# A change to a kernel

A Trainium2 kernel in Tile. Each change is traced through the code before it is run; then its result is given, and at the end why.

## The inputs

From the reference program:

~~~python
kernel_name = 'mk_adj_resnorm_d2_adj_512_7a4ee6'
def setup_inputs(seed: int = 0):
    np.random.seed(seed)
    _w = jnp.asarray
    def _rec_inputs():
        import jax
        import jax.numpy as jnp
        _gk = jax.random.key(seed)
        x = -0.0002928 + 1 * jax.random.normal(jax.random.fold_in(_gk, 1), (128, 128, 512), jnp.float32)
        _a = jax.random.bernoulli(jax.random.fold_in(_gk, 2), 0.125, (128, 128))
        _af = _a.astype(jnp.float32)
        adj = _af
        return x, adj
    x, adj = _rec_inputs()
    def _L0_gnn_setup():
        import jax, jax.numpy as jnp
        import numpy as np
        B, N, D, H = (4, 2048, 512, 8)
        HD = D // H
        key = jax.random.key(seed)
        ks = jax.random.split(key, 10)
        x = jax.random.normal(ks[0], (B, N, D), dtype=jnp.float32)
        adj = (jax.random.uniform(ks[1], (N, N)) < 0.1).astype(jnp.float32)
        s = 1.0 / np.sqrt(D)
        Wq = jax.random.normal(ks[2], (D, D), dtype=jnp.float32) * s
        Wk = jax.random.normal(ks[3], (D, D), dtype=jnp.float32) * s
        Wv = jax.random.normal(ks[4], (D, D), dtype=jnp.float32) * s
        Wo = jax.random.normal(ks[5], (D, D), dtype=jnp.float32) * s
        bq = jnp.zeros((D,), jnp.float32)
        bk = jnp.zeros((D,), jnp.float32)
        bv = jnp.zeros((D,), jnp.float32)
        bo = jnp.zeros((D,), jnp.float32)
        return {'x': x, 'adj': adj, 'Wq': Wq, 'bq': bq, 'Wk': Wk, 'bk': bk, 'Wv': Wv, 'bv': bv, 'Wo': Wo, 'bo': bo}
    _L0_gnn_all = _L0_gnn_setup()
    _L0_gnn_in = {k: v for k, v in _L0_gnn_all.items() if k in ('Wq', 'bq', 'Wk', 'bk', 'Wv', 'bv', 'Wo', 'bo', )}
    del _L0_gnn_all
    def _L1_gnn_setup():
        import jax, jax.numpy as jnp
        import numpy as np
        ALPHA = 0.2
        key = jax.random.key(seed)
        k0, k1, k2, k3 = jax.random.split(key, 4)
        B, N, C, F = (64, 1024, 512, 512)
        x = jax.random.normal(k0, (B, N, C), dtype=jnp.float32)
        W = jax.random.normal(k1, (C, F), dtype=jnp.float32) * (1.414 / np.sqrt(C + F))
        a = jax.random.normal(k2, (2 * F, 1), dtype=jnp.float32) * (1.414 / np.sqrt(2 * F + 1))
        beta = jnp.ones((1,), dtype=jnp.float32)
        mask = (jax.random.uniform(k3, (N, N)) < 0.3).astype(jnp.float32)
        return {'x': x, 'W': W, 'a': a, 'beta': beta, 'mask': mask}
    _L1_gnn_all = _L1_gnn_setup()
    _L1_gnn_in = {k: v for k, v in _L1_gnn_all.items() if k in ('W', 'a', 'beta', )}
    del _L1_gnn_all
    return {
        "x": x,
        "adj": adj,
        "L0_gnn_Wq": _L0_gnn_in["Wq"],
        "L0_gnn_bq": _L0_gnn_in["bq"],
        "L0_gnn_Wk": _L0_gnn_in["Wk"],
        "L0_gnn_bk": _L0_gnn_in["bk"],
        "L0_gnn_Wv": _L0_gnn_in["Wv"],
        "L0_gnn_bv": _L0_gnn_in["bv"],
        "L0_gnn_Wo": _L0_gnn_in["Wo"],
        "L0_gnn_bo": _L0_gnn_in["bo"],
        "L1_gnn_W": _L1_gnn_in["W"],
        "L1_gnn_a": _L1_gnn_in["a"],
        "L1_gnn_beta": _L1_gnn_in["beta"],
    }
~~~

## The kernel

This version passes the check below.

~~~python
from contextlib import ExitStack
import concourse.bass as bass
import concourse.tile as tile
from concourse import mybir
from concourse.masks import make_identity
from concourse._compat import with_exitstack
F32 = mybir.dt.float32
AF = mybir.ActivationFunctionType
ALU = mybir.AluOpType
AX = mybir.AxisListType
P = 128
Q = 32
EPS = 1e-5
ALPHA = 0.2
NEG = 1000000000.0
STEP = 41.0
@with_exitstack
def gnn_two_layers(
    ctx: ExitStack,
    tc: tile.TileContext,
    x: bass.AP,
    adj: bass.AP,
    wq: bass.AP,
    bq: bass.AP,
    wk: bass.AP,
    bk: bass.AP,
    wv: bass.AP,
    bv: bass.AP,
    wo: bass.AP,
    bo: bass.AP,
    w1: bass.AP,
    a1: bass.AP,
    beta: bass.AP,
    out: bass.AP,
):
    nc = tc.nc
    B, N, D = x.shape
    H = 8
    HD = D // H
    NC = D // P
    HP = H // 2
    G = 2
    NG = B // G
    HF = D // 2
    SCALE = 1.0 / HD**0.5
    assert N == P and NC == 2 * G and HP == NC
    cpool = ctx.enter_context(tc.tile_pool(name="const", bufs=1))
    grp = ctx.enter_context(tc.tile_pool(name="grp", bufs=2))
    wk2 = ctx.enter_context(tc.tile_pool(name="wk2", bufs=2))
    st = ctx.enter_context(tc.tile_pool(name="st", bufs=3))
    ps_mm = ctx.enter_context(tc.tile_pool(name="ps_mm", bufs=4, space=bass.MemoryType.PSUM))
    ps_sc = ctx.enter_context(tc.tile_pool(name="ps_sc", bufs=2, space=bass.MemoryType.PSUM))
    scr = ctx.enter_context(tc.tile_pool(name="scr", bufs=4, space=bass.MemoryType.DRAM))
    def load_blocks(g):
        t = grp.tile([P, G, 4, P], F32, tag="xb", name=f"xblk_{g}", bufs=2)
        for a in range(4):
            nc.sync.dma_start(
                out=t[a * Q : (a + 1) * Q].rearrange("r t b d -> r (t b) d"),
                in_=x[g * G : (g + 1) * G, :, a * P : (a + 1) * P].rearrange(
                    "t (b r) d -> r (t b) d", r=Q
                ),
            )
        return t
    def load_x(b):
        t = wk2.tile([P, D], F32, tag="x", name=f"x_{b}", bufs=4)
        nc.sync.dma_start(out=t, in_=x[b])
        return t
    def turned(name):
        return cpool.tile([P, NC, D], F32, tag=name, name=name)
    def load_turned(t, src, cols):
        for a in range(4):
            nc.sync.dma_start(
                out=t[a * Q : (a + 1) * Q, :, cols],
                in_=src[a * P : (a + 1) * P, cols].rearrange("(m c) f -> c m f", c=Q),
            )
    def broadcast(pool, src, n, name):
        t = pool.tile([P, n], F32, tag=name, name=name)
        nc.scalar.dma_start(out=t, in_=src.rearrange("(o n) -> o n", o=1).broadcast_to([P, n]))
        return t
    def column(src, name):
        t = cpool.tile([P, NC], F32, tag=name, name=name)
        nc.scalar.dma_start(out=t, in_=src.rearrange("(c p) -> p c", p=P))
        return t
    wv_sb, wq_sb, wk_sb = turned("wv_sb"), turned("wq_sb"), turned("wk_sb")
    xblk = {0: load_blocks(0)}
    for half in range(2):
        cols = slice(half * HF, (half + 1) * HF)
        load_turned(wq_sb, wq, cols)
        load_turned(wk_sb, wk, cols)
        if half == 0:
            bq_c = column(bq, "bq_c")
            bk_c = column(bk, "bk_c")
    load_turned(wv_sb, wv, slice(0, D))
    adj_sb = cpool.tile([P, N], F32, tag="adj_sb", name="adj_sb")
    nc.scalar.dma_start(out=adj_sb, in_=adj)
    xblk[1] = load_blocks(1)
    xn = {b: load_x(b) for b in range(G)}
    bo_b = broadcast(cpool, bo, D, "bo_b")
    bv_c = column(bv, "bv_c")
    beta_b = broadcast(cpool, beta, 1, "beta_b")
    a_b = broadcast(grp, a1.rearrange("f o -> (f o)"), 2 * D, "xb0")
    wo_sb = cpool.tile([P, NC, D], F32, tag="wo_sb", name="wo_sb")
    nc.sync.dma_start(out=wo_sb, in_=wo.rearrange("(c p) f -> p c f", p=P))
    w1_sb = cpool.tile([P, NC, D], F32, tag="w1_sb", name="w1_sb")
    nc.sync.dma_start(out=w1_sb, in_=w1.rearrange("(c p) f -> p c f", p=P))
    ident = cpool.tile([P, P], F32, tag="ident", name="ident")
    make_identity(nc, ident)
    mhalf = cpool.tile([P, G], F32, tag="mhalf", name="mhalf")
    nc.gpsimd.memset(mhalf, -0.5)
    amask = cpool.tile([P, N], F32, tag="amask", name="amask")
    nc.vector.tensor_scalar(amask, adj_sb, 1.0, NEG, ALU.subtract, ALU.mult)
    beta_i = cpool.tile([P, P], F32, tag="beta_i", name="beta_i")
    nc.vector.tensor_scalar(beta_i, ident, beta_b, None, ALU.mult)
    wa_row = [cpool.tile([P, D], F32, tag=f"wa_row{j}", name=f"wa_row{j}") for j in range(2)]
    wa_col = cpool.tile([P, 2, NC], F32, tag="wa_col", name="wa_col")
    def wa_columns():
        for j in range(2):
            for c in range(NC):
                t = wk2.tile([P, D], F32, tag="u", name=f"wa_t_{j}_{c}")
                nc.vector.scalar_tensor_tensor(
                    t, w1_sb[:, c, :], 1.0, a_b[:, j * D : (j + 1) * D], ALU.mult, ALU.mult,
                    accum_out=wa_col[:, j, c : c + 1],
                )
    def wa_rows():
        for j in range(2):
            pt = ps_mm.tile([P, NC, P], F32, tag="mm", name=f"pwa_{j}")
            for c in range(NC):
                nc.tensor.transpose(
                    pt[:, c, :], wa_col[:, j, c : c + 1].broadcast_to([P, P]), ident
                )
            mean = st.tile([P, 1], F32, tag="wm", name=f"wa_mean_{j}")
            row = wa_row[j]
            nc.vector.tensor_copy(row, pt.rearrange("p c n -> p (c n)"))
            nc.vector.reduce_sum(mean, row, axis=AX.X)
            nc.vector.tensor_scalar(mean, mean, 1.0 / D, None, ALU.mult)
            nc.vector.tensor_scalar(row, row, mean, None, ALU.subtract)
    xT, qT, kT, pqk, vb, pv = {}, {}, {}, {}, {}, {}
    def turn_x(g, t):
        if t == 0:
            xT[g] = grp.tile([P, NC, G * N], F32, tag="xT", name=f"xT_{g}")
        nc.vector.transpose(
            xT[g][:, :, t * N : (t + 1) * N].rearrange("p m (b r) -> p b m r", r=Q),
            xblk[g][:, t].rearrange("p b (m c) -> p b m c", c=Q),
        )
    def qk_chunk(g, m, w_sb, name):
        if m % 2 == 0:
            pqk[name, m // 2] = ps_mm.tile([P, 2, G * N], F32, tag="mm", name=f"p{name}_{g}_{m}")
        for c in range(NC):
            nc.tensor.matmul(
                pqk[name, m // 2][:, m % 2, :], w_sb[:, c, m * P : (m + 1) * P], xT[g][:, c, :],
                start=(c == 0), stop=(c == NC - 1),
            )
    def qk_evict(g, m, tiles, b_c, name):
        if m == 0:
            tiles[g] = grp.tile([P, NC, G * N], F32, tag=name, name=f"{name}_{g}")
        bias = b_c[:, m : m + 2].rearrange("p (m o) -> p m o", o=1)
        nc.vector.tensor_tensor(
            tiles[g][:, m : m + 2, :], pqk[name, m // 2], bias.broadcast_to([P, 2, G * N]), ALU.add
        )
    def v_product(b):
        g, i = divmod(b, G)
        pv[b] = ps_mm.tile([P, D], F32, tag="mm", name=f"pv_{b}")
        for c in range(NC):
            nc.tensor.matmul(
                pv[b], xT[g][:, c, i * N : (i + 1) * N], wv_sb[:, c, :],
                start=(c == 0), stop=(c == NC - 1),
            )
    def v_evict(b):
        vb[b] = wk2.tile([P, D], F32, tag="v", name=f"v_{b}", bufs=4)
        nc.scalar.copy(vb[b], pv.pop(b))
    psc, s_t, nmax, rsum, rinv, sb, scr_t, ab, xr = {}, {}, {}, {}, {}, {}, {}, {}, {}
    def scores(b):
        g, i = divmod(b, G)
        psc[b] = ps_sc.tile([P, 2, HP, N], F32, tag="sc", name=f"psc_{b}")
        rows = slice(i * N, (i + 1) * N)
        for m in range(HP):
            for j in range(2):
                feats = slice(j * HD, (j + 1) * HD)
                nc.tensor.matmul(
                    psc[b][:, j, m, :], qT[g][feats, m, rows], kT[g][feats, m, rows],
                    start=True, stop=True,
                )
    def mask(b):
        s_t[b] = wk2.tile([P, H, N], F32, tag="s", name=f"s_{b}")
        nc.vector.scalar_tensor_tensor(
            s_t[b], psc.pop(b).rearrange("p j m n -> p (j m) n"), SCALE,
            amask.rearrange("p (o n) -> p o n", o=1).broadcast_to([P, H, N]),
            ALU.mult, ALU.add,
        )
    def row_max(b):
        nmax[b] = st.tile([P, H], F32, tag="nmax", name=f"nmax_{b}")
        nc.vector.tensor_reduce(nmax[b], s_t[b], AX.X, ALU.max, negate=True)
    def exps(b):
        rsum[b] = st.tile([P, H], F32, tag="rsum", name=f"rsum_{b}")
        for h in range(H):
            nc.scalar.activation(
                s_t[b][:, h, :], s_t[b][:, h, :], AF.Exp, bias=nmax[b][:, h : h + 1],
                accum_out=rsum[b][:, h : h + 1],
            )
    def row_inv(b):
        rinv[b] = st.tile([P, H], F32, tag="rinv", name=f"rinv_{b}")
        nc.vector.reciprocal(rinv[b], rsum.pop(b))
    def normalise(b):
        sb[b] = wk2.tile([P, 4, H, Q], F32, tag="sb", name=f"sb_{b}")
        s = s_t.pop(b)
        for h in range(H):
            nc.scalar.mul(
                sb[b][:, :, h, :], s[:, h, :].rearrange("p (b c) -> p b c", c=Q),
                rinv[b][:, h : h + 1],
            )
    def attn_write(b):
        scr_t[b] = scr.tile([P, 4, H * Q], F32, tag="scr", name=f"scr_{b}")
        nc.sync.dma_start(out=scr_t[b], in_=sb.pop(b).rearrange("p b h c -> p b (h c)"))
    def attn_read(b):
        ab[b] = wk2.tile([P, 4, H * Q], F32, tag="ab", name=f"ab_{b}")
        for n in range(4):
            nc.sync.dma_start(
                out=ab[b][n * Q : (n + 1) * Q],
                in_=scr_t[b][:, n, :].rearrange("(a r) e -> r a e", r=Q),
            )
    def residual(b):
        xr[b] = wk2.tile([P, D], F32, tag="xr", name=f"xr_{b}", bufs=4)
        nc.gpsimd.tensor_tensor(xr[b], xn.pop(b), bo_b, ALU.add)
    attnT, po, oT, pw, y, x1, stats, mv, ve, rstd, s12 = ({} for _ in range(11))
    def turn_attn(b, half):
        if half == 0:
            attnT[b] = wk2.tile([P, H, N], F32, tag="attnT", name=f"attnT_{b}")
        rows = slice(2 * half, 2 * half + 2)
        nc.vector.transpose(
            attnT[b].rearrange("p h (a r) -> p a h r", r=Q)[:, rows],
            ab[b].rearrange("p a (h c) -> p a h c", c=Q)[:, rows],
        )
    def attend(b):
        po[b] = ps_mm.tile([P, NC, N], F32, tag="mm", name=f"po_{b}")
        for m in range(HP):
            for j in range(2):
                h = 2 * m + j
                nc.tensor.matmul(
                    po[b][j * HD : (j + 1) * HD, m, :],
                    vb[b][:, h * HD : (h + 1) * HD],
                    attnT[b][:, j * HP + m, :],
                    start=True, stop=True,
                )
    def attend_evict(b):
        oT[b] = wk2.tile([P, NC, N], F32, tag="oT", name=f"oT_{b}")
        nc.vector.tensor_tensor(
            oT[b], po.pop(b),
            bv_c.rearrange("p (m o) -> p m o", o=1).broadcast_to([P, NC, N]), ALU.add,
        )
    def project(b):
        pw[b] = ps_mm.tile([P, D], F32, tag="mm", name=f"pw_{b}")
        for c in range(NC):
            nc.tensor.matmul(
                pw[b], oT[b][:, c, :], wo_sb[:, c, :], start=(c == 0), stop=(c == NC - 1)
            )
    def residual_sum(b):
        y[b] = wk2.tile([P, D], F32, tag="y", name=f"y_{b}")
        nc.vector.tensor_tensor(y[b], pw.pop(b), xr.pop(b), ALU.add)
    def bn_stats(src, b, name):
        stats[b] = st.tile([P, nc.vector.BN_STATS_DIM], F32, tag="stats", name=f"stats_{name}_{b}")
        nc.vector.bn_stats(stats[b], src[b])
    def bn_aggr(b, name):
        g, i = divmod(b, G)
        if i == 0:
            mv[name, g] = st.tile(
                [P, G, nc.vector.BN_AGGR_DIM], F32, tag=f"mv{name}", name=f"mv_{name}_{g}"
            )
        nc.vector.bn_aggr(mv[name, g][:, i, :], stats.pop(b))
    def add_eps(g, name):
        ve[name, g] = st.tile([P, G], F32, tag=f"ve{name}", name=f"ve_{name}_{g}")
        nc.vector.tensor_scalar(ve[name, g], mv[name, g][:, :, 1], EPS, None, ALU.add)
    def inv_std(g, name):
        rstd[name, g] = st.tile([P, G], F32, tag=f"rstd{name}", name=f"rstd_{name}_{g}")
        nc.gpsimd.tensor_tensor(rstd[name, g], ve.pop((name, g)), mhalf, ALU.pow)
    def row_product(b, j):
        g, i = divmod(b, G)
        if i == 0 and j == 0:
            s12[g] = st.tile([P, G, 2], F32, tag="s12", name=f"s12_{g}")
        z = wk2.tile([P, D], F32, tag="u", name=f"ya_{b}_{j}")
        nc.vector.scalar_tensor_tensor(
            z, y[b], 1.0, wa_row[j], ALU.mult, ALU.mult, accum_out=s12[g][:, i, j : j + 1]
        )
    def scale_s(g):
        s = st.tile([P, G, 2], F32, tag="s12n", name=f"s12n_{g}")
        r = rstd["c", g].rearrange("p (i o) -> p i o", o=1).broadcast_to([P, G, 2])
        nc.vector.tensor_tensor(s, s12[g], r, ALU.mult)
        s12[g] = s
    def norm_c(b):
        g, i = divmod(b, G)
        x1[b] = wk2.tile([P, D], F32, tag="x1", name=f"x1_{b}", bufs=4)
        nc.vector.tensor_scalar(
            x1[b], y.pop(b), mv["c", g][:, i, 0:1], rstd["c", g][:, i : i + 1],
            ALU.subtract, ALU.mult,
        )
    pb, ev, ee, emax, esum, einv, att, pat, attT = ({} for _ in range(9))
    def spread_s2(g):
        pb[g] = ps_mm.tile([P, G, N], F32, tag="mm", name=f"pb_{g}")
        for i in range(G):
            nc.tensor.transpose(pb[g][:, i, :], s12[g][:, i, 1:2].broadcast_to([P, P]), ident)
    def edge(g, i):
        if i == 0:
            ev[g] = wk2.tile([P, G, N], F32, tag="ev", name=f"ev_{g}")
        nc.vector.scalar_tensor_tensor(
            ev[g][:, i, :], pb[g][:, i, :], s12[g][:, i, 0:1], adj_sb, ALU.add, ALU.mult
        )
    def leaky(g):
        ee[g] = wk2.tile([P, G, N], F32, tag="ee", name=f"ee_{g}")
        nc.vector.scalar_tensor_tensor(ee[g], ev[g], ALPHA, ev[g], ALU.mult, ALU.max)
    def edge_max(g):
        emax[g] = st.tile([P, G], F32, tag="emax", name=f"emax_{g}")
        nc.vector.tensor_reduce(emax[g], ee[g], AX.X, ALU.max, negate=True)
    def edge_exp(g):
        esum[g] = st.tile([P, G], F32, tag="esum", name=f"esum_{g}")
        for i in range(G):
            nc.scalar.activation(
                ee[g][:, i, :], ee[g][:, i, :], AF.Exp, bias=emax[g][:, i : i + 1],
                accum_out=esum[g][:, i : i + 1],
            )
    def edge_inv(g):
        einv[g] = st.tile([P, G], F32, tag="einv", name=f"einv_{g}")
        nc.vector.reciprocal(einv[g], esum.pop(g))
    def weights(g, i):
        if i == 0:
            att[g] = wk2.tile([P, G, N], F32, tag="att", name=f"att_{g}")
        nc.vector.scalar_tensor_tensor(
            att[g][:, i, :], ee[g][:, i, :], einv[g][:, i : i + 1], beta_i, ALU.mult, ALU.add
        )
    def turn_weights(g):
        pat[g] = ps_mm.tile([P, G, N], F32, tag="mm", name=f"pat_{g}")
        for i in range(G):
            nc.tensor.transpose(pat[g][:, i, :], att[g][:, i, :], ident)
    def weights_evict(g):
        attT[g] = wk2.tile([P, G, N], F32, tag="attT", name=f"attT_{g}")
        nc.vector.tensor_copy(attT[g], pat.pop(g))
    pz, zT, py, ex, u, nmr, o_t = ({} for _ in range(7))
    def aggregate(b):
        g, i = divmod(b, G)
        pz[b] = ps_mm.tile([P, NC, N], F32, tag="mm", name=f"pz_{b}")
        for c in range(NC):
            nc.tensor.matmul(
                pz[b][:, c, :], x1[b][:, c * P : (c + 1) * P], attT[g][:, i, :],
                start=True, stop=True,
            )
    def aggregate_evict(b):
        zT[b] = wk2.tile([P, NC, N], F32, tag="zT", name=f"zT_{b}")
        nc.scalar.copy(zT[b], pz.pop(b))
    def transform(b):
        py[b] = ps_mm.tile([P, D], F32, tag="mm", name=f"py_{b}")
        for c in range(NC):
            nc.tensor.matmul(
                py[b], zT[b][:, c, :], w1_sb[:, c, :], start=(c == 0), stop=(c == NC - 1)
            )
    def elu_exp(b):
        ex[b] = wk2.tile([P, D], F32, tag="ex", name=f"ex_{b}")
        nc.scalar.activation(ex[b], py[b], AF.Exp)
    def elu_max(b):
        u[b] = wk2.tile([P, D], F32, tag="uf", name=f"u_{b}", bufs=3)
        nc.vector.scalar_tensor_tensor(u[b], py.pop(b), 0.0, x1.pop(b), ALU.max, ALU.add)
    def elu_sum(b):
        nc.vector.scalar_tensor_tensor(u[b], ex.pop(b), 1.0, u[b], ALU.min, ALU.add)
    def shift(g):
        nmr[g] = st.tile([P, G], F32, tag="nmr", name=f"nmr_{g}")
        nc.vector.scalar_tensor_tensor(
            nmr[g], mv["f", g][:, :, 0], -1.0, rstd["f", g], ALU.mult, ALU.mult
        )
    def norm_f(b):
        g, i = divmod(b, G)
        o_t[b] = wk2.tile([P, D], F32, tag="o", name=f"o_{b}")
        nc.scalar.activation(
            o_t[b], u.pop(b), AF.Identity,
            bias=nmr[g][:, i : i + 1], scale=rstd["f", g][:, i : i + 1],
        )
    def store(b):
        nc.sync.dma_start(out=out[b], in_=o_t.pop(b))
    def fetch_blocks(g):
        if g not in xblk:
            xblk[g] = load_blocks(g)
    def fetch_x(b):
        if b not in xn:
            xn[b] = load_x(b)
    pieces = []
    def at(place, fn, *args):
        pieces.append((place, len(pieces), fn, args))
    def lay(g):
        t0 = g * STEP
        b0, b1 = g * G, g * G + 1
        def put(*rows):
            for place, fn, *args in rows:
                at(t0 + place, fn, *args)
        put(
            (-52.0, fetch_blocks, g), (-14.0, fetch_x, b0), (-13.0, fetch_x, b1),
            (19.7, attn_write, b0), (22.2, attn_write, b1),
            (22.7, attn_read, b0), (25.2, attn_read, b1),
            (87.5, store, b0), (88.0, store, b1),
            (-23.1, qk_chunk, g, 0, wq_sb, "qT"), (-21.4, qk_chunk, g, 1, wq_sb, "qT"),
            (-19.7, qk_chunk, g, 2, wq_sb, "qT"), (-17.7, qk_chunk, g, 3, wq_sb, "qT"),
            (-16.0, qk_chunk, g, 0, wk_sb, "kT"), (-14.2, qk_chunk, g, 1, wk_sb, "kT"),
            (-12.3, qk_chunk, g, 2, wk_sb, "kT"), (-8.7, qk_chunk, g, 3, wk_sb, "kT"),
            (2.0, scores, b0), (2.9, scores, b1), (4.0, v_product, b0), (7.5, v_product, b1),
            (41.0, attend, b0), (41.9, attend, b1), (52.0, project, b0), (55.4, project, b1),
            (64.2, spread_s2, g), (69.6, turn_weights, g),
            (71.5, aggregate, b0), (72.4, aggregate, b1),
            (75.2, transform, b0), (78.6, transform, b1),
            (-32.0, turn_x, g, 0), (-31.3, turn_x, g, 1),
            (-18.3, qk_evict, g, 0, qT, bq_c, "qT"), (-15.9, qk_evict, g, 2, qT, bq_c, "qT"),
            (-11.6, qk_evict, g, 0, kT, bk_c, "kT"), (-6.7, qk_evict, g, 2, kT, bk_c, "kT"),
            (4.2, mask, b0), (5.4, row_max, b0), (6.6, mask, b1), (7.9, row_max, b1),
            (11.3, row_inv, b0), (17.7, row_inv, b1),
            (30.1, turn_attn, b0, 0), (30.8, turn_attn, b0, 1),
            (31.5, turn_attn, b1, 0), (32.2, turn_attn, b1, 1),
            (43.6, attend_evict, b0), (44.3, attend_evict, b1),
            (55.7, residual_sum, b0), (56.4, bn_stats, y, b0, "c"), (57.1, row_product, b0, 0),
            (57.8, row_product, b0, 1), (58.5, bn_aggr, b0, "c"),
            (59.1, residual_sum, b1), (59.8, bn_stats, y, b1, "c"), (60.5, bn_aggr, b1, "c"),
            (60.7, add_eps, g, "c"), (60.9, row_product, b1, 0), (61.5, row_product, b1, 1),
            (62.2, scale_s, g), (62.4, norm_c, b0), (63.0, norm_c, b1),
            (64.5, edge, g, 0), (64.8, edge, g, 1), (65.2, leaky, g), (65.6, edge_max, g),
            (67.4, edge_inv, g), (67.5, weights, g, 0), (67.8, weights, g, 1),
            (69.9, weights_evict, g),
            (78.7, elu_max, b0), (79.4, elu_sum, b0), (80.1, bn_stats, u, b0, "f"),
            (80.8, bn_aggr, b0, "f"),
            (82.1, elu_max, b1), (82.8, elu_sum, b1), (83.5, bn_stats, u, b1, "f"),
            (84.2, bn_aggr, b1, "f"), (84.3, add_eps, g, "f"), (86.0, shift, g),
            (6.9, exps, b0), (11.4, v_evict, b0), (12.0, exps, b1), (16.7, v_evict, b1),
            (17.3, normalise, b0), (19.6, normalise, b1), (66.0, edge_exp, g),
            (72.5, aggregate_evict, b0), (73.4, aggregate_evict, b1),
            (78.6, elu_exp, b0), (82.0, elu_exp, b1), (86.2, norm_f, b0), (87.0, norm_f, b1),
            (3.6, residual, b0), (4.9, residual, b1),
            (60.8, inv_std, g, "c"), (84.5, inv_std, g, "f"),
        )
    for g in range(NG):
        lay(g)
    at(STEP - 6.0, wa_columns)
    at(STEP + 10.9, wa_rows)
    with tc.manual_schedule():
        for _, _, fn, args in sorted(pieces, key=lambda p: p[:2]):
            fn(*args)
_INS = [
    "x", "adj", "L0_gnn_Wq", "L0_gnn_bq", "L0_gnn_Wk", "L0_gnn_bk", "L0_gnn_Wv", "L0_gnn_bv",
    "L0_gnn_Wo", "L0_gnn_bo", "L1_gnn_W", "L1_gnn_a", "L1_gnn_beta",
]
_OUTS = [((128, 128, 512), "float32")]
def kernel(**inputs):
    import numpy as _np
    import concourse.bacc as _bacc
    import concourse.tile as _tile
    from concourse import mybir as _mybir
    from concourse.bass_utils import run_bass_kernel_spmd as _run
    nc = _bacc.Bacc("TRN2", target_bir_lowering=False, num_devices=1)
    arrays, args = {}, []
    for name in _INS:
        a = _np.ascontiguousarray(inputs[name])
        arrays[f"in_{name}_dram"] = a
        args.append(nc.dram_tensor(f"in_{name}_dram", a.shape, _mybir.dt.from_np(a.dtype), kind="ExternalInput").ap())
    for i, (shape, dtype) in enumerate(_OUTS):
        dt = _mybir.dt.from_np(_np.dtype(dtype))
        args.append(nc.dram_tensor(f"out_{i}_dram", shape, dt, kind="ExternalOutput").ap())
    with _tile.TileContext(nc) as tc:
        gnn_two_layers(tc, *args)
    r = _run(nc, [arrays], core_ids=[0])
    got = tuple(r.results[0][f"out_{i}_dram"] for i in range(len(_OUTS)))
    return got[0]
~~~

## The check

Each version is built for the chip and then run in the instruction-level simulator with its race detector on. The run must end, and the outputs must be finite and agree with the reference within bounds. A version can fail by a data race, a semaphore race, a deadlock, NaN or inf, wrong values, a read of memory that it has not written, or a refusal by the build. The simulator fills memory that was never written with NaN and refuses most reads of bytes that still belong to an earlier tile. Tile gives a tile its slot at its first write; tiles of one tag take their slots in the order in which the code first writes them, while other ready work may be reordered; a deadlock over slots is found when the kernel is built.

## Change 1, to the kernel above

~~~diff
--- before.py
+++ after.py
@@ -13,7 +13,7 @@
 EPS = 1e-5
 ALPHA = 0.2
 NEG = 1000000000.0
-STEP = 41.0
+STEP = 38.80
 @with_exitstack
 def gnn_two_layers(
     ctx: ExitStack,
@@ -48,11 +48,10 @@
     grp = ctx.enter_context(tc.tile_pool(name="grp", bufs=2))
     wk2 = ctx.enter_context(tc.tile_pool(name="wk2", bufs=2))
     st = ctx.enter_context(tc.tile_pool(name="st", bufs=3))
-    ps_mm = ctx.enter_context(tc.tile_pool(name="ps_mm", bufs=4, space=bass.MemoryType.PSUM))
-    ps_sc = ctx.enter_context(tc.tile_pool(name="ps_sc", bufs=2, space=bass.MemoryType.PSUM))
+    ps_mm = ctx.enter_context(tc.tile_pool(name="ps_mm", bufs=8, space=bass.MemoryType.PSUM))
     scr = ctx.enter_context(tc.tile_pool(name="scr", bufs=4, space=bass.MemoryType.DRAM))
     def load_blocks(g):
-        t = grp.tile([P, G, 4, P], F32, tag="xb", name=f"xblk_{g}", bufs=2)
+        t = grp.tile([P, G, 4, P], F32, tag="xb", name=f"xblk_{g}", bufs=1)
         for a in range(4):
             nc.sync.dma_start(
                 out=t[a * Q : (a + 1) * Q].rearrange("r t b d -> r (t b) d"),
@@ -62,7 +61,7 @@
             )
         return t
     def load_x(b):
-        t = wk2.tile([P, D], F32, tag="x", name=f"x_{b}", bufs=4)
+        t = wk2.tile([P, D], F32, tag="x", name=f"x_{b}", bufs=2)
         nc.sync.dma_start(out=t, in_=x[b])
         return t
     def turned(name):
@@ -93,12 +92,11 @@
     load_turned(wv_sb, wv, slice(0, D))
     adj_sb = cpool.tile([P, N], F32, tag="adj_sb", name="adj_sb")
     nc.scalar.dma_start(out=adj_sb, in_=adj)
-    xblk[1] = load_blocks(1)
     xn = {b: load_x(b) for b in range(G)}
     bo_b = broadcast(cpool, bo, D, "bo_b")
     bv_c = column(bv, "bv_c")
     beta_b = broadcast(cpool, beta, 1, "beta_b")
-    a_b = broadcast(grp, a1.rearrange("f o -> (f o)"), 2 * D, "xb0")
+    a_b = broadcast(cpool, a1.rearrange("f o -> (f o)"), 2 * D, "a_b")
     wo_sb = cpool.tile([P, NC, D], F32, tag="wo_sb", name="wo_sb")
     nc.sync.dma_start(out=wo_sb, in_=wo.rearrange("(c p) f -> p c f", p=P))
     w1_sb = cpool.tile([P, NC, D], F32, tag="w1_sb", name="w1_sb")
@@ -113,28 +111,40 @@
     nc.vector.tensor_scalar(beta_i, ident, beta_b, None, ALU.mult)
     wa_row = [cpool.tile([P, D], F32, tag=f"wa_row{j}", name=f"wa_row{j}") for j in range(2)]
     wa_col = cpool.tile([P, 2, NC], F32, tag="wa_col", name="wa_col")
-    def wa_columns():
-        for j in range(2):
-            for c in range(NC):
-                t = wk2.tile([P, D], F32, tag="u", name=f"wa_t_{j}_{c}")
-                nc.vector.scalar_tensor_tensor(
-                    t, w1_sb[:, c, :], 1.0, a_b[:, j * D : (j + 1) * D], ALU.mult, ALU.mult,
-                    accum_out=wa_col[:, j, c : c + 1],
-                )
-    def wa_rows():
-        for j in range(2):
-            pt = ps_mm.tile([P, NC, P], F32, tag="mm", name=f"pwa_{j}")
-            for c in range(NC):
-                nc.tensor.transpose(
-                    pt[:, c, :], wa_col[:, j, c : c + 1].broadcast_to([P, P]), ident
-                )
-            mean = st.tile([P, 1], F32, tag="wm", name=f"wa_mean_{j}")
-            row = wa_row[j]
-            nc.vector.tensor_copy(row, pt.rearrange("p c n -> p (c n)"))
-            nc.vector.reduce_sum(mean, row, axis=AX.X)
-            nc.vector.tensor_scalar(mean, mean, 1.0 / D, None, ALU.mult)
-            nc.vector.tensor_scalar(row, row, mean, None, ALU.subtract)
-    xT, qT, kT, pqk, vb, pv = {}, {}, {}, {}, {}, {}
+    def wa_column(j, c):
+        t = wk2.tile([P, D], F32, tag="u", name=f"wa_t_{j}_{c}", bufs=1)
+        nc.vector.scalar_tensor_tensor(
+            t, w1_sb[:, c, :], 1.0, a_b[:, j * D : (j + 1) * D], ALU.mult, ALU.mult,
+            accum_out=wa_col[:, j, c : c + 1],
+        )
+    wa_ps = {}
+    def wa_turn(j):
+        wa_ps[j] = ps_mm.tile([P, NC, P], F32, tag="mm", name=f"pwa_{j}")
+        for c in range(NC):
+            nc.tensor.transpose(
+                wa_ps[j][:, c, :], wa_col[:, j, c : c + 1].broadcast_to([P, P]), ident
+            )
+    def wa_centre(j):
+        mean = st.tile([P, 1], F32, tag="wm", name=f"wa_mean_{j}")
+        row = wa_row[j]
+        nc.vector.tensor_copy(row, wa_ps[j].rearrange("p c n -> p (c n)"))
+        nc.vector.reduce_sum(mean, row, axis=AX.X)
+        nc.vector.tensor_scalar(mean, mean, 1.0 / D, None, ALU.mult)
+        nc.vector.tensor_scalar(row, row, mean, None, ALU.subtract)
+    left = {}
+    def weight_sums(name, w_sb, eng):
+        t = cpool.tile([P, 3, G, HF], F32, tag=f"s_{name}", name=f"s_{name}")
+        a11, a21 = w_sb[:, :2, :HF], w_sb[:, :2, HF:]
+        a12, a22 = w_sb[:, 2:, :HF], w_sb[:, 2:, HF:]
+        s2, s3, s4 = t[:, 0], t[:, 1], t[:, 2]
+        eng.tensor_tensor(s3, a11, a21, ALU.subtract)
+        eng.tensor_tensor(a21, a21, a22, ALU.add)
+        eng.tensor_tensor(s2, a21, a11, ALU.subtract)
+        eng.tensor_tensor(s4, a12, s2, ALU.subtract)
+        left[name] = {1: a11, 2: a12, 3: s4, 4: a22, 5: a21, 6: s2, 7: s3}
+    xT, right, tx, qT, kT, vb, main, side, part = {}, {}, {}, {}, {}, {}, {}, {}, {}
+    BIAS = {"q": bq_c, "k": bk_c}
+    OUT = {"q": qT, "k": kT}
     def turn_x(g, t):
         if t == 0:
             xT[g] = grp.tile([P, NC, G * N], F32, tag="xT", name=f"xT_{g}")
@@ -142,57 +152,107 @@
             xT[g][:, :, t * N : (t + 1) * N].rearrange("p m (b r) -> p b m r", r=Q),
             xblk[g][:, t].rearrange("p b (m c) -> p b m c", c=Q),
         )
-    def qk_chunk(g, m, w_sb, name):
-        if m % 2 == 0:
-            pqk[name, m // 2] = ps_mm.tile([P, 2, G * N], F32, tag="mm", name=f"p{name}_{g}_{m}")
-        for c in range(NC):
-            nc.tensor.matmul(
-                pqk[name, m // 2][:, m % 2, :], w_sb[:, c, m * P : (m + 1) * P], xT[g][:, c, :],
-                start=(c == 0), stop=(c == NC - 1),
-            )
-    def qk_evict(g, m, tiles, b_c, name):
-        if m == 0:
-            tiles[g] = grp.tile([P, NC, G * N], F32, tag=name, name=f"{name}_{g}")
-        bias = b_c[:, m : m + 2].rearrange("p (m o) -> p m o", o=1)
-        nc.vector.tensor_tensor(
-            tiles[g][:, m : m + 2, :], pqk[name, m // 2], bias.broadcast_to([P, 2, G * N]), ALU.add
-        )
-    def v_product(b):
-        g, i = divmod(b, G)
-        pv[b] = ps_mm.tile([P, D], F32, tag="mm", name=f"pv_{b}")
-        for c in range(NC):
-            nc.tensor.matmul(
-                pv[b], xT[g][:, c, i * N : (i + 1) * N], wv_sb[:, c, :],
-                start=(c == 0), stop=(c == NC - 1),
-            )
-    def v_evict(b):
-        vb[b] = wk2.tile([P, D], F32, tag="v", name=f"v_{b}", bufs=4)
-        nc.scalar.copy(vb[b], pv.pop(b))
+    def x_sum(g, n):
+        b11, b12 = xT[g][:, :2, :N], xT[g][:, :2, N:]
+        b21, b22 = xT[g][:, 2:, :N], xT[g][:, 2:, N:]
+        if n == 1:
+            tx[g] = grp.tile([P, 4, 2, N], F32, tag="tx", name=f"tx_{g}")
+        t1, t2, t3, t4 = (tx[g][:, i] for i in range(4))
+        to, a, b = {1: (t1, b12, b11), 2: (t2, b22, t1), 3: (t3, b22, b12), 4: (t4, b21, t2)}[n]
+        nc.gpsimd.tensor_tensor(to, a, b, ALU.subtract)
+        right[g] = {1: b11, 2: b21, 3: b22, 4: t4, 5: t1, 6: t2, 7: t3}
+    def region(name, g, n):
+        if n in (7, 4):
+            return side[name, g]
+        return main[name, g][:, 1 if n == 2 else 0]
+    def product(name, g, n):
+        first = False
+        if n == 1:
+            main[name, g] = ps_mm.tile([P, 2, HF], F32, tag="mm", name=f"p{name}_{g}")
+            first = True
+        if n == 7:
+            if name == "k":
+                side["k", g] = side["qk", g][:, 1]
+            else:
+                t = ps_mm.tile([P, 2, HF], F32, tag="mm", name=f"e{name}_{g}")
+                side["qk", g] = t
+                side[name, g] = t[:, 0]
+                first = True
+        out = region(name, g, n)
+        a, b = left[name][n], right[g][n]
+        if name == "v":
+            for c in range(2):
+                nc.tensor.matmul(
+                    out, b[:, c, :], a[:, c, :], start=first and c == 0, stop=(c == 1)
+                )
+        else:
+            for m in range(2):
+                for c in range(2):
+                    nc.tensor.matmul(
+                        out[:, m * N : (m + 1) * N], a[:, c, m * P : (m + 1) * P], b[:, c, :],
+                        start=first and m == 0 and c == 0, stop=(c == 1),
+                    )
+    def take(name, g, n, dst, half):
+        src = region(name, g, n)
+        if name == "v":
+            nc.scalar.copy(dst, src)
+        else:
+            for m in range(2):
+                col = BIAS[name][:, 2 * half + m : 2 * half + m + 1]
+                nc.scalar.activation(
+                    dst[:, m, :], src[:, m * N : (m + 1) * N], AF.Identity, bias=col
+                )
+    def take_part(name, g, n, half):
+        shape = [P, HF] if name == "v" else [P, 2, N]
+        t = wk2.tile(shape, F32, tag=f"part{name}{n}", name=f"part_{name}{n}_{g}", bufs=1)
+        take(name, g, n, t, half)
+        part[name, g, n] = t
+    def block(name, g, i, j):
+        if name == "v":
+            return vb[g * G + j][:, i * HF : (i + 1) * HF]
+        return OUT[name][g][:, 2 * i : 2 * i + 2, j * N : (j + 1) * N]
+    def result(name, g):
+        if name == "v":
+            for b in range(g * G, (g + 1) * G):
+                vb[b] = wk2.tile([P, D], F32, tag="v", name=f"v_{b}")
+        else:
+            OUT[name][g] = grp.tile([P, NC, G * N], F32, tag=name, name=f"{name}T_{g}", bufs=1)
+    def take_block(name, g, i, j):
+        take(name, g, 3, block(name, g, i, j), i)
+    def add_block(name, g, i, j, n, m):
+        src = region(name, g, n)
+        if name != "v":
+            src = src.rearrange("p (m n) -> p m n", m=2)
+        nc.vector.tensor_tensor(block(name, g, i, j), src, part.pop((name, g, m)), ALU.add)
     psc, s_t, nmax, rsum, rinv, sb, scr_t, ab, xr = {}, {}, {}, {}, {}, {}, {}, {}, {}
     def scores(b):
         g, i = divmod(b, G)
-        psc[b] = ps_sc.tile([P, 2, HP, N], F32, tag="sc", name=f"psc_{b}")
+        psc[b] = [
+            ps_mm.tile([P, HP, N], F32, tag="mm", name=f"psc_{b}_{j}") for j in range(2)
+        ]
         rows = slice(i * N, (i + 1) * N)
         for m in range(HP):
             for j in range(2):
                 feats = slice(j * HD, (j + 1) * HD)
                 nc.tensor.matmul(
-                    psc[b][:, j, m, :], qT[g][feats, m, rows], kT[g][feats, m, rows],
+                    psc[b][j][:, m, :], qT[g][feats, m, rows], kT[g][feats, m, rows],
                     start=True, stop=True,
                 )
-    def mask(b):
-        s_t[b] = wk2.tile([P, H, N], F32, tag="s", name=f"s_{b}")
+    def mask(b, j):
+        if j == 0:
+            s_t[b] = wk2.tile([P, H, N], F32, tag="s", name=f"s_{b}")
         nc.vector.scalar_tensor_tensor(
-            s_t[b], psc.pop(b).rearrange("p j m n -> p (j m) n"), SCALE,
-            amask.rearrange("p (o n) -> p o n", o=1).broadcast_to([P, H, N]),
+            s_t[b][:, j * HP : (j + 1) * HP, :], psc[b][j], SCALE,
+            amask.rearrange("p (o n) -> p o n", o=1).broadcast_to([P, HP, N]),
             ALU.mult, ALU.add,
         )
     def row_max(b):
         nmax[b] = st.tile([P, H], F32, tag="nmax", name=f"nmax_{b}")
         nc.vector.tensor_reduce(nmax[b], s_t[b], AX.X, ALU.max, negate=True)
-    def exps(b):
-        rsum[b] = st.tile([P, H], F32, tag="rsum", name=f"rsum_{b}")
-        for h in range(H):
+    def exps(b, k):
+        if k == 0:
+            rsum[b] = st.tile([P, H], F32, tag="rsum", name=f"rsum_{b}")
+        for h in range(2 * k, 2 * k + 2):
             nc.scalar.activation(
                 s_t[b][:, h, :], s_t[b][:, h, :], AF.Exp, bias=nmax[b][:, h : h + 1],
                 accum_out=rsum[b][:, h : h + 1],
@@ -200,12 +260,12 @@
     def row_inv(b):
         rinv[b] = st.tile([P, H], F32, tag="rinv", name=f"rinv_{b}")
         nc.vector.reciprocal(rinv[b], rsum.pop(b))
-    def normalise(b):
-        sb[b] = wk2.tile([P, 4, H, Q], F32, tag="sb", name=f"sb_{b}")
-        s = s_t.pop(b)
-        for h in range(H):
+    def normalise(b, k):
+        if k == 0:
+            sb[b] = wk2.tile([P, 4, H, Q], F32, tag="sb", name=f"sb_{b}", bufs=1)
+        for h in range(2 * k, 2 * k + 2):
             nc.scalar.mul(
-                sb[b][:, :, h, :], s[:, h, :].rearrange("p (b c) -> p b c", c=Q),
+                sb[b][:, :, h, :], s_t[b][:, h, :].rearrange("p (b c) -> p b c", c=Q),
                 rinv[b][:, h : h + 1],
             )
     def attn_write(b):
@@ -261,7 +321,7 @@
         nc.vector.bn_stats(stats[b], src[b])
     def bn_aggr(b, name):
         g, i = divmod(b, G)
-        if i == 0:
+        if (name, g) not in mv:
             mv[name, g] = st.tile(
                 [P, G, nc.vector.BN_AGGR_DIM], F32, tag=f"mv{name}", name=f"mv_{name}_{g}"
             )
@@ -274,9 +334,9 @@
         nc.gpsimd.tensor_tensor(rstd[name, g], ve.pop((name, g)), mhalf, ALU.pow)
     def row_product(b, j):
         g, i = divmod(b, G)
-        if i == 0 and j == 0:
+        if g not in s12:
             s12[g] = st.tile([P, G, 2], F32, tag="s12", name=f"s12_{g}")
-        z = wk2.tile([P, D], F32, tag="u", name=f"ya_{b}_{j}")
+        z = wk2.tile([P, D], F32, tag="u", name=f"ya_{b}_{j}", bufs=1)
         nc.vector.scalar_tensor_tensor(
             z, y[b], 1.0, wa_row[j], ALU.mult, ALU.mult, accum_out=s12[g][:, i, j : j + 1]
         )
@@ -287,7 +347,7 @@
         s12[g] = s
     def norm_c(b):
         g, i = divmod(b, G)
-        x1[b] = wk2.tile([P, D], F32, tag="x1", name=f"x1_{b}", bufs=4)
+        x1[b] = wk2.tile([P, D], F32, tag="x1", name=f"x1_{b}", bufs=3)
         nc.vector.tensor_scalar(
             x1[b], y.pop(b), mv["c", g][:, i, 0:1], rstd["c", g][:, i : i + 1],
             ALU.subtract, ALU.mult,
@@ -354,7 +414,7 @@
         ex[b] = wk2.tile([P, D], F32, tag="ex", name=f"ex_{b}")
         nc.scalar.activation(ex[b], py[b], AF.Exp)
     def elu_max(b):
-        u[b] = wk2.tile([P, D], F32, tag="uf", name=f"u_{b}", bufs=3)
+        u[b] = wk2.tile([P, D], F32, tag="uf", name=f"u_{b}", bufs=2)
         nc.vector.scalar_tensor_tensor(u[b], py.pop(b), 0.0, x1.pop(b), ALU.max, ALU.add)
     def elu_sum(b):
         nc.vector.scalar_tensor_tensor(u[b], ex.pop(b), 1.0, u[b], ALU.min, ALU.add)
@@ -388,50 +448,70 @@
             for place, fn, *args in rows:
                 at(t0 + place, fn, *args)
         put(
-            (-52.0, fetch_blocks, g), (-14.0, fetch_x, b0), (-13.0, fetch_x, b1),
-            (19.7, attn_write, b0), (22.2, attn_write, b1),
-            (22.7, attn_read, b0), (25.2, attn_read, b1),
-            (87.5, store, b0), (88.0, store, b1),
-            (-23.1, qk_chunk, g, 0, wq_sb, "qT"), (-21.4, qk_chunk, g, 1, wq_sb, "qT"),
-            (-19.7, qk_chunk, g, 2, wq_sb, "qT"), (-17.7, qk_chunk, g, 3, wq_sb, "qT"),
-            (-16.0, qk_chunk, g, 0, wk_sb, "kT"), (-14.2, qk_chunk, g, 1, wk_sb, "kT"),
-            (-12.3, qk_chunk, g, 2, wk_sb, "kT"), (-8.7, qk_chunk, g, 3, wk_sb, "kT"),
-            (2.0, scores, b0), (2.9, scores, b1), (4.0, v_product, b0), (7.5, v_product, b1),
-            (41.0, attend, b0), (41.9, attend, b1), (52.0, project, b0), (55.4, project, b1),
-            (64.2, spread_s2, g), (69.6, turn_weights, g),
-            (71.5, aggregate, b0), (72.4, aggregate, b1),
-            (75.2, transform, b0), (78.6, transform, b1),
-            (-32.0, turn_x, g, 0), (-31.3, turn_x, g, 1),
-            (-18.3, qk_evict, g, 0, qT, bq_c, "qT"), (-15.9, qk_evict, g, 2, qT, bq_c, "qT"),
-            (-11.6, qk_evict, g, 0, kT, bk_c, "kT"), (-6.7, qk_evict, g, 2, kT, bk_c, "kT"),
-            (4.2, mask, b0), (5.4, row_max, b0), (6.6, mask, b1), (7.9, row_max, b1),
-            (11.3, row_inv, b0), (17.7, row_inv, b1),
-            (30.1, turn_attn, b0, 0), (30.8, turn_attn, b0, 1),
-            (31.5, turn_attn, b1, 0), (32.2, turn_attn, b1, 1),
-            (43.6, attend_evict, b0), (44.3, attend_evict, b1),
-            (55.7, residual_sum, b0), (56.4, bn_stats, y, b0, "c"), (57.1, row_product, b0, 0),
-            (57.8, row_product, b0, 1), (58.5, bn_aggr, b0, "c"),
-            (59.1, residual_sum, b1), (59.8, bn_stats, y, b1, "c"), (60.5, bn_aggr, b1, "c"),
-            (60.7, add_eps, g, "c"), (60.9, row_product, b1, 0), (61.5, row_product, b1, 1),
-            (62.2, scale_s, g), (62.4, norm_c, b0), (63.0, norm_c, b1),
-            (64.5, edge, g, 0), (64.8, edge, g, 1), (65.2, leaky, g), (65.6, edge_max, g),
-            (67.4, edge_inv, g), (67.5, weights, g, 0), (67.8, weights, g, 1),
-            (69.9, weights_evict, g),
-            (78.7, elu_max, b0), (79.4, elu_sum, b0), (80.1, bn_stats, u, b0, "f"),
-            (80.8, bn_aggr, b0, "f"),
-            (82.1, elu_max, b1), (82.8, elu_sum, b1), (83.5, bn_stats, u, b1, "f"),
-            (84.2, bn_aggr, b1, "f"), (84.3, add_eps, g, "f"), (86.0, shift, g),
-            (6.9, exps, b0), (11.4, v_evict, b0), (12.0, exps, b1), (16.7, v_evict, b1),
-            (17.3, normalise, b0), (19.6, normalise, b1), (66.0, edge_exp, g),
-            (72.5, aggregate_evict, b0), (73.4, aggregate_evict, b1),
-            (78.6, elu_exp, b0), (82.0, elu_exp, b1), (86.2, norm_f, b0), (87.0, norm_f, b1),
-            (3.6, residual, b0), (4.9, residual, b1),
-            (60.8, inv_std, g, "c"), (84.5, inv_std, g, "f"),
+            (-49.70, fetch_blocks, g), (-30.30, turn_x, g, 0), (-25.19, turn_x, g, 1),
+            (-24.32, x_sum, g, 1), (-23.62, x_sum, g, 2), (-23.41, product, "q", g, 1),
+            (-23.09, fetch_x, b1), (-22.92, x_sum, g, 3), (-22.52, product, "k", g, 1),
+            (-22.30, take_part, "q", g, 1, 0), (-21.83, fetch_x, b0),
+            (-21.41, take_part, "k", g, 1, 0), (-19.90, product, "q", g, 6),
+            (-18.79, take_part, "q", g, 6, 1), (-18.76, product, "k", g, 6),
+            (-18.73, x_sum, g, 4), (-17.87, product, "q", g, 7),
+            (-17.65, take_part, "k", g, 6, 1), (-16.98, product, "k", g, 7),
+            (-16.09, product, "q", g, 5), (-15.20, product, "q", g, 2),
+            (-14.98, take_part, "q", g, 5, 1), (-14.31, product, "k", g, 5),
+            (-14.14, result, "q", g), (-14.14, add_block, "q", g, 1, 1, 7, 5),
+            (-13.72, add_block, "q", g, 0, 0, 2, 1), (-13.20, take_part, "k", g, 5, 1),
+            (-13.17, product, "k", g, 2), (-12.36, result, "k", g),
+            (-12.36, add_block, "k", g, 1, 1, 7, 5), (-12.28, product, "q", g, 3),
+            (-11.94, add_block, "k", g, 0, 0, 2, 1), (-11.17, take_block, "q", g, 0, 1),
+            (-9.55, product, "k", g, 3), (-8.66, product, "q", g, 4),
+            (-8.44, take_block, "k", g, 0, 1), (-7.77, product, "k", g, 4),
+            (-7.55, add_block, "q", g, 1, 0, 4, 6), (-6.66, add_block, "k", g, 1, 0, 4, 6),
+            (0.19, residual, b1), (1.45, residual, b0), (1.97, scores, b0), (3.09, scores, b1),
+            (3.31, mask, b0, 0), (3.99, product, "v", g, 1), (4.00, mask, b0, 1),
+            (4.69, row_max, b0), (5.05, product, "v", g, 2), (5.27, take_part, "v", g, 1, 0),
+            (5.91, mask, b1, 0), (6.13, exps, b0, 0), (6.60, mask, b1, 1), (6.92, exps, b0, 1),
+            (7.29, row_max, b1), (7.71, exps, b0, 2), (8.50, exps, b0, 3), (9.15, result, "v", g),
+            (9.16, add_block, "v", g, 0, 0, 2, 1), (9.29, exps, b1, 0),
+            (9.36, product, "v", g, 6), (10.22, product, "v", g, 7),
+            (10.45, take_part, "v", g, 6, 1), (10.83, exps, b1, 1), (11.62, exps, b1, 2),
+            (12.41, exps, b1, 3), (12.60, row_inv, b0), (13.20, normalise, b0, 0),
+            (13.42, row_inv, b1), (13.84, normalise, b1, 0), (14.44, normalise, b1, 1),
+            (14.53, product, "v", g, 5), (15.62, take_part, "v", g, 5, 1),
+            (16.50, add_block, "v", g, 1, 1, 7, 5), (17.18, product, "v", g, 3),
+            (18.02, normalise, b1, 2), (18.04, product, "v", g, 4), (18.62, normalise, b1, 3),
+            (19.22, normalise, b0, 1), (19.44, attn_write, b1), (20.63, take_block, "v", g, 0, 1),
+            (21.73, add_block, "v", g, 1, 0, 4, 6), (22.44, attn_read, b1),
+            (23.11, normalise, b0, 2), (24.45, normalise, b0, 3), (25.27, attn_write, b0),
+            (27.29, turn_attn, b1, 0), (27.94, turn_attn, b1, 1), (28.27, attn_read, b0),
+            (32.57, turn_attn, b0, 0), (33.22, turn_attn, b0, 1), (38.80, attend, b0),
+            (39.91, attend, b1), (40.12, attend_evict, b0), (40.99, attend_evict, b1),
+            (44.73, project, b0), (48.38, residual_sum, b0), (49.07, bn_stats, y, b0, "c"),
+            (49.76, bn_aggr, b0, "c"), (49.89, project, b1), (49.96, row_product, b0, 0),
+            (50.68, row_product, b0, 1), (53.55, residual_sum, b1), (54.24, bn_stats, y, b1, "c"),
+            (54.93, bn_aggr, b1, "c"), (55.13, add_eps, g, "c"), (55.52, inv_std, g, "c"),
+            (56.24, row_product, b1, 0), (56.96, row_product, b1, 1), (57.68, scale_s, g),
+            (57.84, norm_c, b0), (58.36, norm_c, b1), (58.60, spread_s2, g), (59.07, edge, g, 0),
+            (59.38, edge, g, 1), (59.69, leaky, g), (60.11, edge_max, g), (60.76, edge_exp, g),
+            (62.14, edge_inv, g), (62.31, weights, g, 0), (62.62, weights, g, 1),
+            (64.19, turn_weights, g), (64.66, weights_evict, g), (66.22, aggregate, b0),
+            (67.14, aggregate, b1), (67.36, aggregate_evict, b0), (68.28, aggregate_evict, b1),
+            (70.73, transform, b0), (74.17, transform, b1), (74.39, elu_exp, b0),
+            (74.39, elu_max, b0), (75.21, elu_sum, b0), (75.90, bn_stats, u, b0, "f"),
+            (76.59, bn_aggr, b0, "f"), (77.83, elu_exp, b1), (77.83, elu_max, b1),
+            (99.77, elu_sum, b1), (106.19, bn_stats, u, b1, "f"), (106.88, bn_aggr, b1, "f"),
+            (107.08, add_eps, g, "f"), (107.47, inv_std, g, "f"), (108.41, shift, g),
+            (108.79, norm_f, b0), (109.55, norm_f, b1), (109.69, store, b0), (110.45, store, b1),
         )
     for g in range(NG):
         lay(g)
-    at(STEP - 6.0, wa_columns)
-    at(STEP + 10.9, wa_rows)
+    at(-23.71, weight_sums, "q", wq_sb, nc.vector)
+    at(-23.61, weight_sums, "k", wk_sb, nc.vector)
+    at(-23.51, weight_sums, "v", wv_sb, nc.gpsimd)
+    for j in range(2):
+        for c in range(NC):
+            at(10.0 + 4 * j + c, wa_column, j, c)
+        at(20.0 + j, wa_turn, j)
+        at(23.0 + j, wa_centre, j)
     with tc.manual_schedule():
         for _, _, fn, args in sorted(pieces, key=lambda p: p[:2]):
             fn(*args)
~~~

### Trace

1. Hunks in order.
- `STEP` goes from 41.0 to 38.80.
- PSUM: `ps_sc` is removed and `ps_mm` gets `bufs=8`, so tag `mm` holds all eight banks.
- `xb` bufs 2→1, `x` 4→2. The early `load_blocks(1)` is gone. `a_b` moves to the const pool.
- `wa_columns`/`wa_rows` are split into `wa_column`, `wa_turn` and `wa_centre`; `u` gets `bufs=1`.
- `weight_sums` adds tiles `s_q`, `s_k`, `s_v` and overwrites a quarter of each weight. `x_sum` adds `tx`.
- `product`, `take`, `add_block` and `result` replace the q/k/v products and evictions. `qT`/`kT` take bufs=1, `v` takes bufs=2, and `part*` tags take bufs=1.
- Scores use two one-bank tiles. `mask`, `exps` and `normalise` are split; `sb` goes to `bufs=1`.
- `x1` 4→3, `uf` 3→2. `mv` and `s12` are allocated on first need. The place table is new.

2. Is the seven-product algebra right? For q, A11 is `w_sb[:, :2, :HF]` (first k half, first feature half), A12 is `[:, 2:, :HF]`, and A21, A22 are the `HF:` parts. The code forms s3=A11-A21, then a21=A21+A22, s2=a21-A11, s4=A12-s2. The right side is t1=B12-B11, t2=B22-t1, t3=B22-B12, t4=B21-t2. Region 0 collects P1, P6, P5, P3, which is C12. Region 1 is P2, and with part 1 it gives C11. Side P7 plus part 5 (P1+P6+P5) gives C22; side P7+P4 plus part 6 gives C21. All four blocks are correct. Bias: parts 6 and 5 use half 1, part 1 and the C12 block use half 0, so each block gets it once. For v the operands swap and no bias is added; `attend_evict` adds it.

3. Do the written bits support `start=first and m == 0 and c == 0`? For q, P1 starts at (0,0), clearing the whole 2 KiB bank; columns 128..255 are then overwritten by m=1, c=0 and accumulated by c=1. P2 lands on clear bits in columns 256..511. Side: q P7 at -17.87 clears the bank, and k P7 at -16.98 writes columns 256..511 on clear bits. The PSUM page of the Trainium skill states this rule: a matmul without the first flag overwrites where the bit is clear. v gets its own side tile. Numbers hold.

4. Do the reads fall between the right products? q: take 1 at -22.30 precedes P6 at -19.90; take 6 at -18.79 precedes P5 at -16.09; take 5 at -14.98 precedes P3 at -12.28; add 7,5 at -14.14 precedes P4 at -8.66. k: -21.41/-18.76, -17.65/-14.31, -13.20/-9.55, -12.36/-7.77. v: 5.27/9.36, 10.45/14.53, 15.62/17.18, 16.50/18.04. `result` shares its place with the q and k adds, but stands first in the list. Settled by the sort on `p[:2]`.

5. Who writes the new operands first? `weight_sums` "q" at -23.71 precedes P1 at -23.41; "k" at -23.61 precedes -22.52; "v" at -23.51 precedes 3.99. `x_sum` 1 at -24.32 sets `right[g]`. `wa_column` 10..17, `wa_turn` 20, 21, `wa_centre` 23, 24 precede `row_product` at 49.96. GpSimd operands here are all SBUF, so legal.

6. PSUM slots, folded by 38.80: main q 15.39→27.63, main k 16.28→30.36, side qk 20.93→32.14, main v 3.99→20.63, side v 10.22→21.73. Around 20 there is also `pb` 19.80→20.58, and once the two `pwa` tiles until 23 and 24. That is at most seven. Near 3.99 the score tiles and main v make four. Eight slots suffice.

7. Slots in SBUF. `xb`: the next fetch at -10.90 follows the last turn at -25.19. `x`: group 1 fetches at 15.71 and 16.97, after the residuals at 0.19 and 1.45. `qT`: next `result` at 24.66, after scores at 3.09. `v`: first write 47.96 follows attend at 39.91. `xr`: at most four. `uf`: next `elu_max` 113.19 follows `norm_f` 109.55. `x1`: next 96.64 follows 77.83. `ex`: 113.19 follows 99.77. `part*` tiles end before the next group. `u` is written by VectorE alone, with no reader. None of these starve.

8. `sb` remains: `if k == 0: sb[b] = wk2.tile(... tag="sb" ... bufs=1)`. Is one slot enough? Group 0:
- 13.20 `normalise` b0,0 first writes `sb_0`, which takes the only slot.
- 13.84 `normalise` b1,0 first writes `sb_1`, which needs that slot.
- 14.44, 18.02, 18.62: b1,1 to b1,3.
- 19.22, 23.11, 24.45: b0,1 to b0,3, still writing `sb_0`.
- 25.27 `attn_write` b0 is the last reader of `sb_0`.

So `sb_1` at 13.84 waits for the release of `sb_0`, which follows the DMA at 25.27. That DMA needs b0,1..3, and these are `nc.scalar.mul` calls behind the b1 ones in ScalarE's order. The PSUM page of the Trainium skill says ScalarE's queue is strict FIFO. The calls are issued under `tc.manual_schedule()`, sorted by place, so the printed order is the queue order. The wait closes on itself.

9. Could anything break that cycle? A second slot would, but the tag carries `bufs=1` and no other tile call uses `sb`. `attn_write` b1 at 19.44 also sits ahead of `attn_write` b0 on the sync queue and needs `sb_1`, a second closed path. Only a builder that pulled b0,1..3 ahead of the blocked b1 work, and the b0 DMA ahead of b1's, would escape. The inside of `manual_schedule` is not printed; its name and the hand-made places argue against that.

10. Space: const about 70 KiB, `grp` 28, `wk2` 93, plus small `st` tiles, about 192 KiB against roughly 208. The build has room.

11. Weighing: the algebra, flags, PSUM slots and other tags hold. The `sb` slot fails in the first group, on every schedule that keeps the written order, and the build should find the cycle before any value is computed. The forecast is a deadlock over the slot of `sb`.

Verdict before the run: it deadlocks (chance of passing: 8 in 100).

### Result

The version deadlocked.

~~~text
DeadlockException: Deadlock detected!
Tile sb_1_342 (needed by I-343, InstActivation from kernel.py::267) is waiting for a slot of tag 'sb' of pool 'wk2' (bufs=1); all of that tag's slots are held by sb_0_336.
If the tiles on a line above must be live at the same time, raise bufs= for their tag or give some of them another tag.
  line 538, in kernel: with _tile.TileContext(nc) as tc:
~~~

## Why change 1 failed

Another version passed the same check. Against the failing version:

~~~diff
--- before.py
+++ after.py
@@ -183,7 +183,7 @@
         if name == "v":
             for c in range(2):
                 nc.tensor.matmul(
-                    out, b[:, c, :], a[:, c, :], start=first and c == 0, stop=(c == 1)
+                    out, b[:, c, :], a[:, c, :], start=first and c == 0, stop=(c == 1), skip_group_check=True,
                 )
         else:
             for m in range(2):
@@ -191,6 +191,7 @@
                     nc.tensor.matmul(
                         out[:, m * N : (m + 1) * N], a[:, c, m * P : (m + 1) * P], b[:, c, :],
                         start=first and m == 0 and c == 0, stop=(c == 1),
+                        skip_group_check=True,
                     )
     def take(name, g, n, dst, half):
         src = region(name, g, n)
@@ -262,7 +263,7 @@
         nc.vector.reciprocal(rinv[b], rsum.pop(b))
     def normalise(b, k):
         if k == 0:
-            sb[b] = wk2.tile([P, 4, H, Q], F32, tag="sb", name=f"sb_{b}", bufs=1)
+            sb[b] = wk2.tile([P, 4, H, Q], F32, tag="sb", name=f"sb_{b}")
         for h in range(2 * k, 2 * k + 2):
             nc.scalar.mul(
                 sb[b][:, :, h, :], s_t[b][:, h, :].rearrange("p (b c) -> p b c", c=Q),
~~~

The change alters `normalise` in two ways. It gives tag `sb` one slot with `bufs=1`, and it interleaves the two tiles of a group. `(13.20, normalise, b0, 0)` first writes `sb_0` and takes the slot. `(13.84, normalise, b1, 0)` then makes the first write of `sb_1`, the `InstActivation` I-343 in the message.

`sb_0` is free only after its last reader, `attn_write` b0 at 25.27. That DMA needs the b0 quarters at 19.22, 23.11 and 24.45. All of them are `nc.scalar.mul` calls placed behind the blocked one on ScalarE. `attn_write` b1 at 19.44 likewise stands ahead of the b0 write on the sync queue. The wait therefore depends on itself.

The deciding rule is that a tile takes its slot at its first write and a slot is freed only after the last use of its holder. The first half comes from the check's description; the second is borne out by the message, which shows `sb_1` waiting for the slot that `sb_0` holds. That the sorted order was kept is likely, since `tc.manual_schedule()` is not printed.

The repair drops `bufs=1`, so `sb` gets the pool's two slots from `bufs=2`. Both tiles of a group can live together, which cures the cycle. The passing version also adds `skip_group_check=True` to the two `nc.tensor.matmul` calls in `product`. That argument takes no slot of `sb` and has no part in this deadlock.

The first kernel also had two slots, and its `normalise` wrote all eight heads of b0 at 17.3 before b1 began at 19.6.

On a chip. The build stops while the instructions are being ordered, so no program exists and nothing reaches a chip.

The trace in hindsight. The forecast was right. Step 8 decided it: `sb_1` at 13.84 needs the slot that `sb_0` holds until 25.27, and the message names that pair, tag and `bufs=1`. Step 9's second path, through `attn_write` b1 on the sync queue, rests on the same single slot; the passing version keeps that order but has two slots, so it does not block. Step 9's doubt whether the builder would reorder out of the cycle rested on the unprinted `manual_schedule`, and the result settles it. The failure itself leaves the algebra and written bits of steps 2 and 3 untested, since the build stopped first. The passing version keeps the same products, places and start flags, and its pass supports steps 2 and 3 for the values. It does so with `skip_group_check=True`, which the trace never considered: step 3 and the word "flags" in step 11 looked only at the written bits, not at whether a check on accumulation groups would accept these matmuls. No message shown says whether the version without that argument would be refused.

To carry over. When a change splits the writes of a tile into pieces, interleaves them with another tile of the same tag and lowers that tag's `bufs`, list each tile's first write and last reader in the written order and count how many are live together.
